# A change to a kernel

A Trainium2 kernel in raw Bass. Each change is traced through the code before it is run; then its result is given, and at the end why.

## The inputs

From the reference program:

~~~python
kernel_name = 'mk_lm_tower_d2_tok_ids512_r4_522131'
~~~

The reference program's inputs, by name, type and shape:

~~~text
x: int32 [64, 256]
L0_tok_weight: float32 [8000, 128]
L0_attn_Wqkv: float32 [384, 128]
L0_attn_temperature: float32 [8, 1, 1]
L0_attn_Wproj: float32 [128, 128]
L0_attn_bproj: float32 [128]
L0_ffn_W_router: float32 [128, 32]
L0_ffn_b_router: float32 [32]
L0_ffn_W_up: float32 [8, 128, 341]
L0_ffn_b_up: float32 [8, 341]
L0_ffn_W_down: float32 [32, 341, 128]
L0_ffn_b_down: float32 [32, 128]
L1_attn_Wq: float32 [128, 1024]
L1_attn_Wk: float32 [128, 1024]
L1_attn_Wv: float32 [128, 1024]
L1_attn_Wo: float32 [1024, 128]
L1_attn_bo: float32 [128]
L1_ffn_gate_w: float32 [128, 8]
L1_ffn_gate_b: float32 [8]
L1_ffn_w1: float32 [8, 128, 256]
L1_ffn_b1: float32 [8, 256]
L1_ffn_w2: float32 [8, 256, 128]
L1_ffn_b2: float32 [8, 128]
~~~

## The kernel

This version passes the check below. Parts that the changes do not touch are left out, as marked.

~~~python
from contextlib import ExitStack
import concourse.bass as bass
from concourse import mybir
F32 = mybir.dt.float32
F16 = mybir.dt.float16
F32R = mybir.dt.float32r
BF16 = mybir.dt.bfloat16
U32 = mybir.dt.uint32
U16 = mybir.dt.uint16
I32 = mybir.dt.int32
ALU = mybir.AluOpType
ACT = mybir.ActivationFunctionType
AX = mybir.AxisListType
P = 128
C = 128
NTOK = 64 * 256
NT = NTOK // P
TG = 4
NG = NT // TG
# ... lines 20 to 41 left out
XW = C + 2
# ... lines 43 to 66 left out
def lm_tower(nc, x, L0_tok_weight, L0_attn_Wqkv, L0_attn_temperature, L0_attn_Wproj, L0_attn_bproj,
# ... lines 68 to 70 left out
    with ExitStack() as ctx:
# ... lines 72 to 142 left out
        before = sb("before", [P, P])
# ... lines 144 to 161 left out
        pc = sb("pc", [P, E0, P])
# ... lines 163 to 192 left out
        bo = sb("bo", [P, C])
        hx = sb("hx", [P, 2, 2, C])
        hb = sb("hb", [P, 2, 2, C])
# ... lines 196 to 215 left out
        which = sb("which", [P, E1])
        beforeb = sb("beforeb", [P, P], BF16)
        onesb = sb("onesb", [P, P], BF16)
        xr4s = [kb[:, o:o + 8 * XW].rearrange("p (k j c) -> p k j c", k=2, j=TG) for o in (0, 1552)]
# ... lines 220 to 269 left out
        zx = junk[:].bitcast(F32).rearrange("p (q j c) -> p q j c", q=2, j=TG)
        h3x = pcf[:, 2048:3072].rearrange("p (q j c) -> p q j c", q=2, j=TG)
        res = pcf[:, 3072:4096].rearrange("p (q j c) -> p q j c", q=2, j=TG)
# ... lines 273 to 356 left out
        hb_ready = sem("hb_ready")
# ... lines 358 to 386 left out
        xn4_ready = sem("xn4_ready")
# ... lines 388 to 396 left out
        twice = sem("twice")
# ... lines 398 to 416 left out
        res_step = sem("res_step")
        res_ready = sem("res_ready")
# ... lines 419 to 462 left out
        def _(sp):
# ... lines 464 to 474 left out
            sp.dma_start(bo[:], L1_attn_bo.partition_broadcast(P)).then_inc(w_c, 16)
# ... lines 476 to 497 left out
            def load_up(u, p):
                sp.dma_start(wup[:, p], L0_ffn_W_up[bass.ds(u, 1)].rearrange("a h f -> (a h) f")).then_inc(wup_in[p], 16)
            def load_down(e, p):
                w = L0_ffn_W_down[bass.ds(e, 1)].rearrange("a f h -> (a f) h")
                sp.dma_start(wdn[:, p, 0:2], w[0:2 * P].rearrange("(k p) h -> p k h", p=P)).then_inc(wdn_in[p], 16)
                sp.dma_start(wdn[0:FCH[2], p, 2], w[2 * P:FF]).then_inc(wdn_in[p], 16)
                sp.dma_start(wdn[FCH[2]:FCH[2] + 1, p, 2], L0_ffn_b_down[bass.ds(e, 1)]).then_inc(wdn_in[p], 16)
            for e in range(2):
                load_up(0, e)
                load_down(e, e)
            def reload(v, last):
                for q in range(2 if last else 4):
                    e, p = 4 * v + q, q % 2
                    sp.wait_ge(dn_mm, e + 1)
                    load_up(v + q // 2, p)
                    load_down(e + 2, p)
            for v in range(0, NU - 1):
                reload(v, False)
            reload(NU - 1, True)
            def load_h2(n, p):
                sp.dma_start(hx[:, p], hbuf_b[bass.ds(n, 1)].rearrange("a p j c -> (a p) j c")).then_inc(h2_in[p], 16)
            for p in range(2):
                sp.wait_ge(added[p], 64 * (E0 // 2))
            for p in range(2):
                load_h2(p, p)
            sp.dma_start(w1s, L1_ffn_w1.rearrange("x h f -> h x f")).then_inc(w_c, 16)
            sp.dma_start(w2s.rearrange("p x (k m) -> p x k m", k=2), L1_ffn_w2.rearrange("x (k p) m -> p x k m", p=P)).then_inc(w_c, 16)
            sp.dma_start(b2s, L1_ffn_b2.partition_broadcast(P)).then_inc(w_c, 16)
            sp.wait_ge(consts4, 10 + 3 * NK)
            for k in range(NK):
                sp.dma_start(spread_rows[BASES[k] + E1 * REGS[k]:BASES[k] + AREAS[k]].rearrange("(j p) c -> p j c", p=P),
                             padrow[:].unsqueeze(1).to_broadcast([P, E1, XW])).then_inc(w_c, 16)
            def make_bundle():
                sp.wait_ge(w_c, 16 * (12 + NK))
                sp.wait_ge(b1_ready, 1)
                place = bundle.rearrange("x p c -> p x c")
                sp.dma_start(place[:, :, 0:F1], w1s).then_inc(bundled, 16)
                sp.dma_start(place[:, :, F1:F1 + 2 * C], w2s).then_inc(bundled, 16)
                sp.dma_start(place[:, :, F1 + 2 * C:F1 + 2 * C + 2], b1T[:]).then_inc(bundled, 16)
                sp.dma_start(place[:, :, F1 + 2 * C + 2:WB], b2s).then_inc(bundled, 16)
            def pad_regions(k):
                g1 = PORTS[k][1]
                sp.wait_ge(table_step, PER_TABLE * k + 1)
                for e in range(E1):
                    end = sp.value_load(ends[0:1, k, e:e + 1], min_val=0, max_val=BASES[k] + E1 * REGS[k] - UT)
                    sp.dma_start(spread_rows[bass.ds(end, UT)], padrow[:]).then_inc(padded, 16)
                sp.wait_ge(bundled, 64)
                sp.wait_ge(padded, 16 * E1 * (k + 1))
                sp.wait_ge(spread, 128 * g1)
                sp.wait_ge(table_ready, k + 1)
            def load_unit(t):
                k = portion_of(t)
                j = t - UNIT0[k]
                if t >= WR:
                    sp.wait_ge(yu_ready, t - WR + 1)
                if t >= XR:
                    sp.wait_ge(z_out[(t - XR) % YR], given(t - XR + 1, (t - XR) % YR))
                r = sp.value_load(unit_r[j:j + 1, k:k + 1], min_val=0, max_val=BASES[k] + AREAS[k] - UT)
                sp.dma_start(xu_at(t), spread_rows[bass.ds(r, UT)]).then_inc(xu_in[t % WR], 16)
                e = sp.value_load(unit_x[j:j + 1, k:k + 1], min_val=0, max_val=E1 - 1)
                sp.dma_start(wu_at(t), bundle[bass.ds(e, 1)].rearrange("a p c -> (a p) c")).then_inc(xu_in[t % WR], 16)
            def load_end(t):
                j = t - END0
                if j >= ER:
                    sp.wait_ge(z_out[(t - ER) % YR], given(t - ER + 1, (t - ER) % YR))
                r = sp.value_load(unit_r[j:j + 1, NK - 1:NK], min_val=0, max_val=BASES[NK - 1] + AREAS[NK - 1] - UT)
                sp.dma_start(xu_at(t), spread_rows[bass.ds(r, UT)]).then_inc(end_in[j % ER], 16)
                if j >= WR and j % 2 == 0:
                    e = sp.value_load(unit_x[j:j + 1, NK - 1:NK], min_val=0, max_val=E1 - 1)
                    sp.dma_start(wu_at(t), bundle[bass.ds(e, 1)].rearrange("a p c -> (a p) c")).then_inc(end_in[j % ER], 16)
            def turn_result(c):
                if c >= 2:
                    sp.wait_ge(res_ready, c - 1)
                    sp.dma_start(out_g[bass.ds(c - 2, 1)].rearrange("a p j c -> (a p) j c"), res[:, c % 2]).then_inc(out_done[c % 2], 16)
                if c < NG:
                    k = portion(c)
                    if c == PORTS[k][0]:
                        for q in range(YR):
                            sp.wait_ge(z_out[q], given(UNIT0[k + 1], q))
                        for q in range(2):
# ... lines 578 to 589 stand in the diff
                    load_h2(n + 2, p)
                if h == O_LAG and n >= 1:
                    store_h(n - 1)
                if u == 2 * H1:
                    make_bundle()
                for k in range(NK):
                    if (i, p, h) == (PORTS[k][1] + 1, 1, 4):
                        pad_regions(k)
                if u + 4 in STEP_AT and STEPS[STEP_AT[u + 4]][0] is not None:
                    load_unit(STEPS[STEP_AT[u + 4]][0])
# ... lines 600 to 605 stand in the diff
            sp.wait_ge(yu_ready, END0)
            sp.wait_ge(head_mm, NB * H1)
            for t in range(UNIT0[NK - 1], UNIT0[NK]):
                load_end(t)
                if t - UNIT0[NK - 1] == 2 * XR and late + 1 < PORTS[NK - 1][0]:
                    turn_result(late + 1)
                if t - UNIT0[NK - 1] == 3 * XR and late + 2 < PORTS[NK - 1][0]:
                    turn_result(late + 2)
            for c in range(PORTS[NK - 1][0], NG + 2):
                turn_result(c)
            for p in range(2):
                sp.wait_ge(out_done[p], 16 * (NG // 2))
        @block.gpsimd
        def _(pool):
            pool.memset(ident[:], 0.0).then_inc(consts, 1)
            pool.memset(ones[:], 1.0).then_inc(consts, 1)
            pool.memset(head[:], 1.0).then_inc(consts, 1)
            pool.memset(vv[:, :, :, C:C + 1], 1.0).then_inc(consts, 1)
            pool.wait_ge(consts, 4)
            pool.affine_select(out=ident[:], in_=ident[:], compare_op=ALU.not_equal, fill=1.0, base=0,
                               pattern=[[-1, P]], channel_multiplier=1).then_inc(consts, 1)
            pool.affine_select(out=head[:], in_=head[:], compare_op=ALU.is_ge, fill=0.0, base=0,
                               pattern=[[1, P]], channel_multiplier=-D0).then_inc(consts, 1)
            pool.wait_ge(consts, 6)
            pool.affine_select(out=head[:], in_=head[:], compare_op=ALU.is_ge, fill=0.0, base=D0 - 1,
                               pattern=[[-1, P]], channel_multiplier=D0).then_inc(consts, 1)
            pool.memset(lanes[:], 0.0).then_inc(consts, 1)
            pool.memset(before[:], 1.0).then_inc(consts, 1)
            pool.memset(ac[:], 1.0).then_inc(consts, 1)
            pool.iota(junkf[:], pattern=[[1, CAP]], base=0, channel_multiplier=0).then_inc(consts, 1)
            pool.iota(slotf[:], pattern=[[P, TG]], base=0, channel_multiplier=1).then_inc(consts, 1)
            pool.iota(tilef[:], pattern=[[0, 1]], base=0, channel_multiplier=P).then_inc(consts, 1)
            pool.wait_ge(consts, 13)
            pool.affine_select(out=before[:], in_=before[:], compare_op=ALU.is_gt, fill=0.0, base=0,
                               pattern=[[1, P]], channel_multiplier=-1).then_inc(consts, 1)
            pool.tensor_copy(slot16[:], junkf[:]).then_inc(consts, 1)
            pool.tensor_copy(slotc[:], slotf[:]).then_inc(consts, 1)
            pool.tensor_copy(tab[:, P:P + 1], tilef[:]).then_inc(consts, 1)
            for k in range(4):
                v = lanes[:].rearrange("p (b m) -> p b m", b=4)
                pool.affine_select(out=v, in_=v, compare_op=ALU.not_equal, fill=1.0, base=-E0 * k,
                                   pattern=[[0, 4], [-1, E0]], channel_multiplier=1).then_inc(lanes_s, 1)
                pool.wait_ge(lanes_s, k + 1)
            pool.iota(whichi[:], pattern=[[1, E1]], base=0, channel_multiplier=0).then_inc(consts4, 1)
            pool.iota(desti[:], pattern=[[1, 2], [2 * P, TG]], base=0, channel_multiplier=2).then_inc(consts4, 1)
            pool.memset(padrow[:, 0:C + 1], 0.0).then_inc(consts4, 1)
            pool.memset(padrow[:, C + 1:XW].bitcast(U32), NOWHERE).then_inc(consts4, 1)
            for k in range(NK):
                pool.iota(row0[:, k], pattern=[[REGS[k], E1]], base=BASES[k], channel_multiplier=0).then_inc(consts4, 1)
                pool.iota(ui[:, k:k + 1], pattern=[[0, 1]], base=BASES[k], channel_multiplier=UT).then_inc(consts4, 1)
            pool.wait_ge(consts4, 4 + 2 * NK)
            pool.tensor_copy(which[:], whichi[:]).then_inc(consts4, 1)
            for k in range(NK):
                pool.tensor_copy(nextrow[:, k], row0[:, k]).then_inc(consts4, 1)
            pool.tensor_copy(row0f[:], row0[:]).then_inc(consts4, 1)
            pool.tensor_copy(dest[:], desti[:]).then_inc(consts4, 1)
            pool.tensor_copy(uf[:], ui[:]).then_inc(consts4, 1)
            pool.tensor_copy(onesb[:], ones[:]).then_inc(consts4, 1)
            pool.tensor_copy(beforeb[:], before[:]).then_inc(consts4, 1)
            pool.memset(causal[:], 0.0).then_inc(consts4, 1)
            pool.tensor_copy(identb[:], ident[:]).then_inc(consts4, 1)
            pool.wait_ge(consts4, 12 + 3 * NK)
            for k in (0, 2):
                pool.affine_select(out=causal[:, k * P:(k + 1) * P], in_=causal[:, k * P:(k + 1) * P], compare_op=ALU.is_ge,
                                   fill=-BIG, base=0, pattern=[[-1, P]], channel_multiplier=1).then_inc(consts4, 1)
            pool.wait_ge(ids_ready, 1)
            def gather(g, w, p):
                q = 2 * w + p
                if g >= 4:
                    pool.wait_ge(gathered[w][p], 64 * (g // 4))
                if g >= 8:
                    pool.wait_ge(h1_ready, g - 7)
                pool.tensor_copy(idst[:, q], ids[:, bass.ds(TG * g, TG)]).then_inc(idst_ready, 1)
                pool.wait_ge(idst_ready, g + 1)
                pool.nop(nofuse=True)
                for j in range(TG):
                    pool.indirect_dma_start(out=xg_at(g)[:, j], out_offset=None, in_=L0_tok_weight,
                                            in_offset=bass.IndirectOffsetOnAxis(ap=idst[:, q, j:j + 1], axis=0))\
                        .then_inc(gathered[w][p], 16)
            def keep_probs(g, p):
                pool.wait_ge(p_ready, g + 1)
                pool.nop(nofuse=True)
                pool.tensor_copy(pa[:, bass.ds(g * TG, TG)], probs_of(p)).then_inc(pa_ready, 1)
            for w in range(2):
                for p in range(2):
                    gather(2 * w + p, w, p)
            def one(v, w):
                i = 2 * v + w
                if within(i + 2):
                    for p in range(2):
                        gather(2 * (i + 2) + p, w, p)
                if within(i - 1):
                    for p in range(2):
                        keep_probs(2 * (i - 1) + p, p)
            rounds(pool, one)
            for p in range(2):
                keep_probs(NG - 2 + p, p)
            def take(e, q):
                p = q % 2
                pool.wait_ge(idx_ready, e + 1)
                pool.nop(nofuse=True)
                for c in range(TG):
                    pool.indirect_dma_start(out=xe[:, p, c], out_offset=None, in_=xrow,
                                            in_offset=bass.IndirectOffsetOnAxis(ap=idx[:, q, c:c + 1], axis=0))\
                        .then_inc(xe_in[p], 16)
            def give(e, p, q):
                pool.wait_ge(ye_ready, e + 1)
                pool.nop(nofuse=True)
                for c in range(TG):
                    pool.indirect_dma_start(out=hbuf, out_offset=bass.IndirectOffsetOnAxis(ap=idx[:, q, c:c + 1], axis=0),
                                            in_=ye[:, p, c], in_offset=None, compute_op=ALU.add).then_inc(added[p], 16)
            for p in range(2):
                pool.wait_ge(stored[p], 16 * NP)
                pool.wait_ge(stored_x[p], 16 * NP)
            take(0, 0)
            take(1, 1)
            def serve(v, last):
                for q in range(4):
                    e, p = 4 * v + q, q % 2
                    if not (last and q >= 2):
                        take(e + 2, (q + 2) % 4)
                    if not (first(v) and q == 0):
                        n = 2 * v + (q + 1) // 2 if q % 2 else 2 * v + q // 2
                        pool.wait_ge(added[1 - p], 64 * n)
                    give(e, p, q)
            serve(0, False)
            for v in range(1, NU - 1):
                serve(v, False)
            serve(NU - 1, True)
# ... lines 735 to 748 stand in the diff
                                        in_=xr4s[g % 2][:, k, j], in_offset=None).then_inc(spread, 16)
            def residual(n):
                i, p = n // 2, n % 2
# ... lines 752 to 759 stand in the diff
                pool.indirect_dma_start(out=zbuf, out_offset=bass.IndirectOffsetOnAxis(
                    ap=xu_at(t)[:, C + 1:XW].bitcast(U32), axis=0), in_=yu[:, t % YR], in_offset=None,
                    bounds_check=2 * NTOK - 1, oob_is_err=False).then_inc(z_out[t % YR], 16)
            def add_rows(c):
# ... lines 764 to 773 stand in the diff
                if h == 0:
                    residual(n)
                if i >= 2 and 1 <= h <= TG:
                    pool.wait_ge(exp_ready, u - 1)
# ... lines 778 to 785 stand in the diff
                    add_residual(RESULT_AT[u - 3])
# ... lines 787 to 793 stand in the diff
            for t in range(UNIT0[NK - 1], UNIT0[NK]):
                give_unit(t)
            for q in range(YR):
                pool.wait_ge(z_out[q], given(UNIT0[NK], q))
        @block.scalar
        def _(act):
            act.wait_ge(consts, 7)
            act.wait_ge(prep_t, 5)
            act.activation(ids[:], bank[0][:, 0:P], ACT.Copy).then_inc(ids_ready, 1)
            act.activation(wqkvT[:], bank[1][:, 0:3 * C], ACT.Copy).then_inc(prep_c, 1)
            act.activation(wprojT[:], bank[2][:, 0:C], ACT.Copy).then_inc(prep_c, 1)
            act.wait_ge(prep_t, 7)
            act.activation(headc[:], bank[3][:, 0:H0], ACT.Copy).then_inc(prep_c, 1)
            act.activation(mtemp[:], bank[4][:, 0:P], ACT.Copy).then_inc(prep_c, 1)
            def normalise(dst, src, a):
                for j in range(TG):
                    ins = act.activation(dst[:, j, 0:C], src[:, j], ACT.Identity, bias=nm[:, a, j:j + 1], scale=rs[:, a, j:j + 1])
                return ins
            def first_norm(g, w, p):
                if not isinstance(g, int) or g >= 2:
                    act.wait_ge(xT_mm, g - 1)
                normalise(xn[:, p], xg_at(g), 2 + p).then_inc(xn_ready, 1)
            def second_norm(g, p, i):
                if not isinstance(g, int) or g >= 2:
                    act.wait_ge(stored_x[p], 16 * i)
                normalise(xr[:, p], h1[:, p], p).then_inc(x2_ready, 1)
            def second_turned(g, p):
                act.wait_ge(x2T_mm, g + 1)
                act.activation(x2T[:, p], bank[4 * p + 3][:, :], ACT.Copy).then_inc(x2T_ready, 1)
            def router_exp(g, p):
                act.wait_ge(lg_sub, g + 1)
                act.activation(lg[:, p], lg[:, p], ACT.Exp).then_inc(lg_exp, 1)
            def probs_turned(g, p):
                act.wait_ge(pT_mm, g + 1)
                act.activation(kb[:, bass.ds(g * P, P)], bank[4 * p + 3][:, 0:P], ACT.Copy).then_inc(pT_ready, 1)
            def one(v, w):
                i = 2 * v + w
                g0, r0 = 2 * i, 2 * (i - 1)
                for p in range(2):
                    act.wait_ge(xT_mm, g0 + p + 1)
                    act.activation(xT[:, p], bank[4 * p][:, :], ACT.Copy).then_inc(xT_ready, 1)
                for p in range(2):
                    for m in range(2):
                        b2 = bank[4 * p + 1 + m][:, :].rearrange("p (j n) -> p j n", j=2)
                        act.wait_ge(kv_mm, 2 * (g0 + p) + m + 1)
                        act.activation(kk[:, p, 2 * m:2 * m + 2], b2[:, :, 0:C], ACT.Relu).then_inc(kv_ready, 1)
                        act.activation(vv[:, p, 2 * m:2 * m + 2, 0:C], b2[:, :, C:2 * C], ACT.Copy).then_inc(kv_ready, 1)
                if within(i - 2):
                    for p in range(2):
                        probs_turned(r0 - 2 + p, p)
                for p in range(2):
                    act.wait_ge(q_mm, g0 + p + 1)
                    act.activation(qT[:, p], bank[4 * p][:, :], ACT.Relu).then_inc(q_ready, 1)
                act.wait_ge(root_ready, i + 2)
                if within(i - 1):
                    for p in range(2):
                        second_norm(r0 + p, p, i - 1)
                if within(i + 1):
                    first_norm(g0 + 2, 1 - w, 0)
                if within(i - 1):
                    for p in range(2):
                        second_turned(r0 + p, p)
                for p in range(2):
                    act.wait_ge(oT_mm, g0 + p + 1)
                    act.activation(oT[:, p], bank[4 * p + 1][:, :], ACT.Copy).then_inc(oT_ready, 1)
                if within(i + 1):
                    first_norm(g0 + 3, 1 - w, 1)
                if within(i - 1):
                    for p in range(2):
                        router_exp(r0 + p, p)
            act.wait_ge(root_ready, 1)
            for p in range(2):
                first_norm(p, 0, p)
            rounds(act, one)
            act.wait_ge(root_ready, NP + 2)
            for p in range(2):
                probs_turned(NG - 4 + p, p)
            for step in (lambda g, p: second_norm(g, p, NP - 1), second_turned, router_exp, probs_turned):
                for p in range(2):
                    step(NG - 2 + p, p)
# ... lines 874 to 1018 left out
        def _(dve):
# ... lines 1020 to 1023 left out
            def stats(src, a, steps):
# ... lines 1025 to 1027 left out
                dve.nop(nofuse=True)
# ... lines 1029 to 1031 left out
            def three_parts(row, out, width):
# ... lines 1033 to 1036 left out
                for k in range(3):
# ... lines 1038 to 1041 left out
                    else:
                        bias.done(dve.scalar_tensor_tensor(out=part, in0=cut, scalar=ident[:, k:k + 1], in1=part, op0=ALU.mult, op1=ALU.add))
# ... lines 1044 to 1046 left out
                bias.done(dve.tensor_copy(out[:].rearrange("p (j c) -> p j c", j=TG), part.unsqueeze(1).to_broadcast([P, TG, width])))
# ... lines 1048 to 1053 left out
            def inv_sqrt(k, steps, v, y, t, h):
                if k != 3:
                    steps.wait()
                if k == 0:
                    ins = dve.tensor_scalar(h, v, EPS, None, ALU.add)
                elif k == 1:
                    ins = dve.tensor_scalar(t.bitcast(U32), h.bitcast(U32), 1, None, ALU.logical_shift_right)
                elif k == 2:
                    ins = dve.tensor_scalar(y.bitcast(I32), t.bitcast(I32), -1.0, float(0x5F3759DF), ALU.mult, ALU.add)
# ... lines 1063 to 1068 left out
                else:
                    ins = dve.scalar_tensor_tensor(out=y, in0=t, scalar=1.5, in1=y, op0=ALU.add, op1=ALU.mult)
# ... lines 1071 to 1087 left out
            def router_max(g, p, steps):
# ... lines 1089 to 1092 left out
                dve.tensor_tensor(lg[:, p], sums, mx[:, p].unsqueeze(2).to_broadcast([P, TG, E0]), ALU.subtract)\
                    .then_inc(lg_sub, 1)
            def router_probs(g, p, steps):
                dve.wait_ge(lg_exp, g + 1)
                steps.done(dve.tensor_reduce(sm[:, p], lg[:, p], AX.X, ALU.add))
# ... lines 1098 to 1102 left out
                dve.tensor_tensor(probs_of(p), lg[:, p], sm[:, p].unsqueeze(2).to_broadcast([P, TG, E0]), ALU.mult)\
# ... lines 1104 to 1108 left out
            def one(v, w):
# ... lines 1110 to 1117 left out
                for p in range(2):
                    s4 = bank[4 * p + 1][:, 0:2 * (C + 1)].rearrange("p (b n) -> p b n", b=2)
                    dve.wait_ge(kvs_mm, g0 + p + 1)
                    dve.tensor_tensor(md[:, p, :, 0:C], s4[:, :, 0:C], mtemp[:].unsqueeze(1).to_broadcast([P, 2, C]), ALU.mult)
                    dve.tensor_tensor(md[:, p, :, C:C + H0], headc[:].unsqueeze(1).to_broadcast([P, 2, H0]),
                                      s4[:, :, C:C + 1].to_broadcast([P, 2, H0]), ALU.mult).then_inc(md_ready, 1)
                for p in range(2):
# ... lines 1125 to 1133 left out
                    for m in range(2):
                        for j in range(2):
                            o5 = ob[m][:, j * (C + H0):j * (C + H0) + C].rearrange("p (h d) -> p h d", h=H0)
                            last = dve.tensor_tensor(oo[:, p, 2 * m + j].rearrange("p (h d) -> p h d", h=H0), o5,
                                                     den[:, p, 2 * m + j].unsqueeze(2).to_broadcast([P, H0, D0]), ALU.mult)
# ... lines 1139 to 1146 left out
                for p in range(2):
# ... lines 1148 to 1151 left out
                    dve.tensor_tensor(h1[:, p], bank[4 * p + 2][:, :].rearrange("p (j c) -> p j c", j=TG), xg_at(g0 + p), ALU.add)\
# ... lines 1153 to 1191 left out
            def add_up(b):
                dve.wait_ge(cnt_mm, b + 1)
                find.done(dve.tensor_reduce(cnt[:], bank[0][:, 0:P], AX.X, ALU.add))
                find.wait()
            def settle(b, bit, k0):
                for k, (c0, c1) in enumerate(PIECES):
                    dve.tensor_scalar(junk[:, c0:c1], half16[:, c0:c1], keep[:, 0:1], cand[:, k0 % 2:k0 % 2 + 1], ALU.subtract, ALU.is_ge)\
                        .then_inc(cnt_ready, 1)
                    if k == 0 and k0 > 0:
                        dve.tensor_tensor(candc[:], keep[:], cand[:, k0 % 2:k0 % 2 + 1], ALU.add).then_inc(cand_ready, 1)
                dve.wait_ge(cand_ready, b + 1)
                after = cand[:, (k0 + 1) % 2:(k0 + 1) % 2 + 1]
                find.done(dve.tensor_scalar(after, candc[:], -0.5 * bit, None, ALU.add))
# ... lines 1205 to 1207 left out
                if bit == 1.0:
                    find.done(dve.tensor_tensor(thr[:], keep[:], after, ALU.add))
# ... lines 1210 to 1214 left out
            dve.tensor_scalar(candc[:], thr[:], 0.5, None, ALU.add).then_inc(cand_ready, 1)
# ... lines 1216 to 1219 left out
            find.done(dve.tensor_scalar(need[:], cnt[:], -1.0, float(CAP - 4 * ATOK), ALU.mult, ALU.add))
# ... lines 1221 to 1238 left out
            find.done(dve.tensor_scalar(quota[:], cnt[:], -1.0, float(CAP), ALU.mult, ALU.add))
# ... lines 1240 to 1247 left out
            def rank(e, n):
# ... lines 1249 to 1252 left out
                dve.tensor_tensor_scan(cum[:, 0], ones[:], sel[:, 0], 0.0, ALU.mult, ALU.add)
                dve.tensor_tensor_scan(cum[:, 1], ones[:], sel[:, 1], 0.0, ALU.mult, ALU.add).then_inc(cum_ready, 1)
            def place(e, n):
# ... lines 1256 to 1259 left out
                n.done(dve.tensor_scalar(edge[:, 0:1], base[:, 1:2], q, base[:, 0:1], ALU.min, ALU.add))
                n.done(dve.tensor_scalar(sel[:, 1], cum[:, 1], base[:, 1:2], q, ALU.add, ALU.min))
                n.wait()
                n.done(dve.scalar_tensor_tensor(out=tab[:, 0:P], in0=cum[:, 0], scalar=base[:, 0:1], in1=sel[:, 1],
                                                op0=ALU.add, op1=ALU.add))
# ... lines 1265 to 1270 left out
            def number(e, q, n, guard):
# ... lines 1272 to 1275 left out
                for c in range(TG):
                    row = bank[5 + c // 2][:, (c % 2) * (P + 1):(c % 2) * (P + 1) + P]
                    ins = dve.tensor_scalar(junk[:, c * P:(c + 1) * P], row, slotc[:, c:c + 1], tbase[:, c:c + 1], ALU.is_le, ALU.add,
# ... lines 1279 to 1291 left out
            def weigh(e, p):
                dve.wait_ge(dn_mm, e + 1)
                dve.tensor_tensor(ye[:, p], bank[4][:, :].rearrange("p (c h) -> p c h", c=TG),
                                  gate[:, p].unsqueeze(2).to_broadcast([P, TG, C]), ALU.mult).then_inc(ye_ready, 1)
# ... lines 1296 to 1325 left out
            def prep_stats(n, p, i):
                n_ = prep_now["steps"] = Steps(dve, prep_step, PREP * n)
                dve.wait_ge(h2_in[p], 16 * (i + 1))
                for j in range(2):
                    n_.done(dve.bn_stats(st3[:, j], hx[:, p, j]))
                n_.wait()
                dve.nop(nofuse=True)
# ... lines 1333 to 1339 left out
            def prep_norm(n, p):
# ... lines 1341 to 1343 left out
                for j in range(2):
                    ins = dve.tensor_scalar(xn3[:, j], hx[:, p, j], mv3[:, j, 0:1], r3[:, 0, j:j + 1], ALU.subtract, ALU.mult)
# ... lines 1346 to 1368 left out
            def gate_stats(g):
# ... lines 1370 to 1375 left out
                dve.nop(nofuse=True)
# ... lines 1377 to 1383 left out
            def gate_norm(g):
# ... lines 1385 to 1388 left out
                for j in range(TG):
                    ins = dve.tensor_scalar(xr4s[g % 2][:, 0, j, 0:C], hh[:, j], mv4[:, j, 0:1], r4[:, 0, j:j + 1], ALU.subtract, ALU.mult)
                ins.then_inc(xn4_ready, 1)
            def gate_logits(g):
                dve.wait_ge(gate_mm, g + 1)
                dve.tensor_tensor(lg4[:], bank[GBANK][:, 0:TG * E1].rearrange("p (j x) -> p j x", j=TG),
                                  gb[:].unsqueeze(1).to_broadcast([P, TG, E1]), ALU.add).then_inc(lg4_ready, 1)
            def gate_top(g):
                n_ = gate_steps["now"]
                dve.wait_ge(lg4_ready, g + 1)
                dve.nop(nofuse=True)
# ... lines 1400 to 1403 left out
                dve.nop(nofuse=True)
# ... lines 1405 to 1408 left out
            def gate_mask(g):
# ... lines 1410 to 1413 left out
                for k in range(2):
                    ins = dve.tensor_tensor(hit[:, k], which[:].unsqueeze(1).to_broadcast([P, TG, E1]),
                                            topf[:, :, k:k + 1].to_broadcast([P, TG, E1]), ALU.is_equal)
                n_.done(ins)
                n_.wait()
                dve.tensor_tensor(mask[:], hit[:, 0], hit[:, 1], ALU.add).then_inc(mask_ready, 1)
            def gate_weights(g):
                n_ = gate_steps["now"]
                dve.wait_ge(gap_exp, g + 1)
                n_.done(dve.tensor_scalar(tw[:, 0], tw[:, 1], 1.0, None, ALU.add))
                xr4 = xr4s[g % 2]
                n_.done(dve.tensor_copy(xr4[:, :, :, C + 1:XW].bitcast(U32).rearrange("p k j a -> p k (j a)"), dest[:]))
                n_.wait()
                n_.done(dve.reciprocal(tw[:, 0], tw[:, 0]))
                n_.done(dve.tensor_scalar(dest[:], dest[:], float(2 * TG * P), None, ALU.add))
# ... lines 1429 to 1431 left out
                n_.done(dve.tensor_copy(xr4[:, :, :, C:C + 1].rearrange("p k j a -> p k (j a)"), tw[:]))
            def gate_place(g):
                n_ = gate_steps["now"]
                dve.wait_ge(rank_mm, g + 1)
                n_.done(dve.tensor_tensor(rk[:], bank[VBANK][:, 0:TG * E1].rearrange("p (j x) -> p j x", j=TG),
                                          nextrow[:, portion(g)].unsqueeze(1).to_broadcast([P, TG, E1]), ALU.add))
                n_.wait()
                dve.tensor_tensor(nextrow[:, portion(g)], nextrow[:, portion(g)], bank[VBANK][:, TG * E1:(TG + 1) * E1], ALU.add).then_inc(rank_read, 1)
# ... lines 1440 to 1443 left out
                n_.done(dve.tensor_reduce(posf[:], posm[:], AX.X, ALU.add))
# ... lines 1445 to 1461 left out
            def finish(n, q, i, p):
                dve.wait_ge(head_mm, H1 * n + H1)
                dve.wait_ge(hb_ready, n + 1)
                if not isinstance(n, int) or n >= 2:
                    dve.wait_ge(h3_out[q], 16 * (i - 1 + p))
                dve.tensor_tensor(h3[:, q], bank[OBANK][:, 0:2 * P].rearrange("p (j c) -> p j c", j=2), hb[:, q], ALU.add)\
                    .then_inc(h3_ready, 1)
            TABLE_PARTS = 7
            def table(k, r):
# ... lines 1471 to 1476 left out
                elif r == 1:
                    n_.done(dve.tensor_scalar(nuni[:], nun[:], float(UT - 1), None, ALU.add))
# ... lines 1479 to 1482 left out
                elif r == 4:
                    n_.done(dve.tensor_tensor_scan(cun[:], ones[:, 0:E1], nun[:], 0.0, ALU.mult, ALU.add))
                    n_.done(dve.tensor_scalar(nun[:], nun[:], -float(UT), float(REGS[k]), ALU.mult, ALU.add))
                elif r == 5:
                    n_.done(dve.tensor_scalar(past[:], cun[:], slotc[:, 0:1], None, ALU.is_le, ALU.add, accum_out=ux[:, 0:1]))
                    n_.wait()
                    n_.done(dve.tensor_tensor(past[:], past[:], nun[:], ALU.mult))
                else:
                    n_.done(dve.tensor_scalar(unit_x[:, k:k + 1], ux[:], float(E1 - 1), None, ALU.min))
                    n_.done(dve.tensor_reduce(ur[:], past[:], AX.X, ALU.add))
                    n_.wait()
                    dve.tensor_tensor(unit_r[:, k:k + 1], uf[:, k:k + 1], ur[:], ALU.add).then_inc(table_ready, 1)
                    assert n_.n == PER_TABLE
            def unit_out(c):
# ... lines 1497 to 1502 left out
                dve.nop(nofuse=True)
                dve.scalar_tensor_tensor(out=yu[:, down % YR], in0=wu_at(down)[:, F1 + 2 * C + 2:WB],
                                         scalar=xu_at(down)[:, C:C + 1], in1=yw[:, down % 2], op0=ALU.mult, op1=ALU.add)\
                    .then_inc(yu_ready, 1)
            def slots(i, last):
                for p in range(2):
                    n = 2 * i + p
                    for h in range(H1):
                        u = H1 * n + h
                        if h in (1, 2, 3) and not (last and p == 1):
                            root = [prep_root, 5 * (h - 1), 1, 1]
                        elif p == 0 and h in (6, 7) and there(i - 1):
                            root = [gate_root, 7 * (h - 6), 1, 2]
                        else:
                            root = [None, 0, 0, 0]
                        def root_step(root=root):
                            for _ in range(root[2]):
                                root[0](root[1])
                                root[1] += 1
                            root[2], root[3] = root[3], root[2]
                        if (p, h) == (1, 7) and there(i - 1):
                            gate_place(i - 1)
                        if (p, h) == (1, 3) and there(i - 1):
                            gate_logits(i - 1)
                        root_step()
                        if there(u - N_LAG):
                            inverses(u - N_LAG, (h - N_LAG) % H1)
                        if there(u - S_LAG):
                            maxima(u - S_LAG, (h - S_LAG) % H1)
                        root_step()
                        if there(u - N_LAG):
                            norm_first(u - N_LAG, (h - N_LAG) % H1)
                        root_step()
                        if there(u - N_LAG):
                            norm_rest(u - N_LAG, (h - N_LAG) % H1)
                        root_step()
                        if there(u - T_LAG):
                            turn(u - T_LAG, (h - T_LAG) % H1)
                        root_step()
                        if h == 0 and not (last and p == 1):
                            prep_stats(n + 1, 1 - p, i + p)
                        if h == 3 and not (last and p == 1):
                            prep_norm(n + 1, 1 - p)
                        if h == 6 and not (last and p == 1):
                            split(n + 1, 1 - p)
                        if h == O_LAG - 1 and there(u - O_LAG):
                            finish(n - 1, 1 - p, i, p)
                        if (p, h) in GATE_SLOTS and there(i - 1):
                            GATE_SLOTS[p, h](i - 1)
                        if u - 1 in STEP_AT:
                            unit_out(STEP_AT[u - 1])
                        for k in range(NK):
                            if i == PORTS[k][1] + 1 and p == 0 and h < TABLE_PARTS:
                                table(k, h)
            split(0, 0)
            GATE_SLOTS = {(0, 5): gate_stats, (0, 7): gate_norm, (1, 4): gate_top,
                          (1, 5): gate_mask, (1, 6): gate_weights}
            slots(0, False)
            slots(1, False)
            for i in range(2, NB // 2 - 1):
                slots(i, False)
            slots(NB // 2 - 1, True)
            U = NB * H1
            inverses(U - 2, H1 - 2)
            maxima(U - 1, H1 - 1)
            norm_first(U - 2, H1 - 2)
            norm_rest(U - 2, H1 - 2)
            turn(U - 4, H1 - 4)
            inverses(U - 1, H1 - 1)
            norm_first(U - 1, H1 - 1)
            norm_rest(U - 1, H1 - 1)
            turn(U - 3, H1 - 3)
            turn(U - 2, H1 - 2)
            turn(U - 1, H1 - 1)
            finish(NB - 1, 1, NB // 2, 0)
            gate_stats(NG - 1)
            for k in range(ROOT):
                gate_root(k)
            gate_norm(NG - 1)
            gate_logits(NG - 1)
            gate_top(NG - 1)
            gate_mask(NG - 1)
            gate_weights(NG - 1)
            gate_place(NG - 1)
            for r in range(TABLE_PARTS):
# ... lines 1588 to 1593 stand in the diff
                dve.tensor_tensor(res[:, p], zx[:, p, :, 0:C], zx[:, p, :, C:2 * C], ALU.add).then_inc(res_step, 1)
                dve.wait_ge(res_step, c + 1)
                dve.tensor_tensor(res[:, p], res[:, p], h3x[:, p], ALU.add).then_inc(res_ready, 1)
            late = len(RESULT_AT)
            for c in range(INSIDE, len(STEPS)):
                unit_out(c)
                for r in range(3):
                    if c - INSIDE == (4, 27, 38)[r] and late + r < PORTS[NK - 1][0]:
                        results(late + r)
            for c in range(PORTS[NK - 1][0], NG):
                results(c)
        @block.tensor
        def _(pe):
            pe.wait_ge(consts, 7)
            pe.wait_ge(w_in, 16 * 7)
            pe.wait_ge(prep_c, 2)
            pe.transpose(bank[0][:, 0:P], idrowf[:], ident[:]).then_inc(prep_t, 1)
            for k in range(3):
                pe.transpose(bank[1][:, k * P:(k + 1) * P], wqkv_n[:, k], ident[:]).then_inc(prep_t, 1)
            pe.transpose(bank[2][:, 0:P], wproj_n[:], ident[:]).then_inc(prep_t, 1)
            pe.transpose(bank[3][:, 0:H0], head[:], ident[0:H0, 0:H0]).then_inc(prep_t, 1)
            pe.matmul(bank[4][:, 0:P], headt[:], head[:], start=True, stop=True).then_inc(prep_t, 1)
            pe.wait_ge(prep_c, 6)
            pe.wait_ge(bias_step, BIAS_STEPS)
            pe.wait_ge(consts4, 11 + 3 * NK)
            def second_turn(g, p):
                pe.wait_ge(x2_ready, g + 1)
                if not isinstance(g, int) or g >= 2:
                    pe.wait_ge(pT_ready, g - 1)
                for j in range(TG):
                    ins = pe.transpose(bank[4 * p + 3][:, j * P:(j + 1) * P], xr[:, p, j, 0:C], ident[:])
                ins.then_inc(x2T_mm, 1)
            def logits(g, p):
                pe.wait_ge(x2T_ready, g + 1)
                pe.matmul(bank[4 * p + 3][:, 0:TG * E0], onesb[:], brout3[:], start=True, stop=False, skip_group_check=True)
                for j in range(TG):
                    ins = pe.matmul(bank[4 * p + 3][:, j * E0:(j + 1) * E0], x2T[:, p, j * P:(j + 1) * P], wrout[:],
                                    start=False, stop=True, skip_group_check=True)
                ins.then_inc(lg_mm, 1)
            def turn_probs(g, p):
                pe.wait_ge(pa_ready, g + 1)
                pe.transpose(bank[4 * p + 3][:, 0:P], pa[:, g * TG:(g + 1) * TG].rearrange("p j e -> p (j e)"), ident[:]).then_inc(pT_mm, 1)
            def one(v, w):
                i = 2 * v + w
                g0, r0 = 2 * i, 2 * (i - 1)
                for p in range(2):
                    pe.wait_ge(xn_ready, g0 + p + 1)
                    for j in range(TG):
                        ins = pe.transpose(bank[4 * p][:, j * P:(j + 1) * P], xn[:, p, j], ident[:])
                    ins.then_inc(xT_mm, 1)
                for p in range(2):
                    pe.wait_ge(xT_ready, g0 + p + 1)
                    if within(i - 1):
                        pe.wait_ge(h1_ready, r0 + p + 1)
                    for m in range(2):
                        for j in range(2):
                            t = 2 * m + j
                            ins = pe.matmul(bank[4 * p + 1 + m][:, j * 2 * C:(j + 1) * 2 * C], xT[:, p, t * P:(t + 1) * P],
                                            wqkvT[:, C:3 * C], start=True, stop=True)
                        ins.then_inc(kv_mm, 1)
                if within(i - 2):
                    for p in range(2):
                        turn_probs(r0 - 2 + p, p)
                for p in range(2):
                    pe.matmul(bank[4 * p][:, :], wqkvT[:, 0:C], xT[:, p], start=True, stop=True).then_inc(q_mm, 1)
                for p in range(2):
                    pe.wait_ge(kv_ready, 4 * (g0 + p) + 4)
                    for b in range(2):
                        for j in range(2):
                            ins = pe.matmul(bank[4 * p + 1][:, b * (C + 1):(b + 1) * (C + 1)], kk[:, p, 2 * b + j],
                                            vv[:, p, 2 * b + j], start=(j == 0), stop=(j == 1))
                    ins.then_inc(kvs_mm, 1)
                for p in range(2):
                    pe.wait_ge(q_ready, g0 + p + 1)
                    pe.wait_ge(md_ready, g0 + p + 1)
                    for m in range(2):
                        for j in range(2):
                            t = 2 * m + j
                            ins = pe.matmul(bank[4 * p + 2 * m][:, j * (C + H0):(j + 1) * (C + H0)], qT[:, p, t * P:(t + 1) * P],
                                            md[:, p, m], start=True, stop=True)
# ... lines 1674 to 1915 left out
            def gate_turn(g):
                pe.wait_ge(xn4_ready, g + 1)
                for j in range(TG):
                    ins = pe.transpose(bank[GBANK][:, j * P:(j + 1) * P], xr4s[g % 2][:, 0, j, 0:C], ident[:])
# ... lines 1920 to 1981 left out
~~~

## The check

Each version is built for the chip and then run in the instruction-level simulator with its race detector on. The run must end, and the outputs must be finite and agree with the reference within bounds. A version can fail by a data race, a semaphore race, a deadlock, NaN or inf, wrong values, a read of memory that it has not written, or a refusal by the build. The simulator fills memory that was never written with NaN and refuses most reads of bytes that still belong to an earlier tile. The race detector takes semaphore waits and drains, with what follows from them, as order. Queue order serves between TensorE's matmuls and transposes, except in the row-tile case below; on another engine it does not order a compute instruction's write after an earlier compute instruction's read, whatever the distance. It also counts as data races, when nothing orders them, two engines on one PSUM bank and 32-partition quadrant, reads included; two matmuls from different row tiles of one tiling mode into one bank and quadrant; and two Pool instructions in which different Q7 cores both read or both write the same 16 partitions, the cores being counted from each operand's start partition. A wait on an engine's compute instruction covers its earlier compute instructions. Most reads of SBUF or PSUM bytes last written under another tensor's name are refused, padding included.

## Change 1, to the kernel above

~~~diff
--- before.py
+++ after.py
@@ -578,12 +578,17 @@
                             sp.wait_ge(h3_out[q], 16 * PORTS[k][1])
                     sp.dma_start(zx[:, c % 2], zbuf_g[bass.ds(c, 1)].rearrange("a p j c -> (a p) j c")).then_inc(z_in[c % 2], 16)
                     sp.dma_start(h3x[:, c % 2], h3buf_g[bass.ds(c, 1)].rearrange("a p j c -> (a p) j c")).then_inc(z_in[c % 2], 16)
+            def double(g):
+                sp.wait_ge(xn4_ready, g + 1)
+                sp.dma_start(xr4s[g % 2][:, 1, :, 0:C], xr4s[g % 2][:, 0, :, 0:C]).then_inc(twice, 16)
             def store_h(n):
                 sp.wait_ge(h3_ready, n + 1)
                 sp.dma_start(h3buf_b[bass.ds(n, 1)].rearrange("a p j c -> (a p) j c"), h3[:, n % 2]).then_inc(h3_out[n % 2], 16)
             for u in range(NB * H1):
                 n, h = u // H1, u % H1
                 i, p = n // 2, n % 2
+                if (p, h) == (1, 0) and 1 <= i <= NG:
+                    double(i - 1)
                 if h == 1 and n + 2 < NB:
                     sp.wait_ge(hb_ready, n + 1)
                     sp.wait_ge(xn3_ready, n + 1)
@@ -600,6 +605,7 @@
                 if u in RESULT_AT:
                     turn_result(RESULT_AT[u])
             store_h(NB - 1)
+            double(NG - 1)
             late = len(RESULT_AT)
             turn_result(late)
             pad_regions(NK - 1)
@@ -735,14 +741,9 @@
             for p in range(2):
                 pool.wait_ge(added[p], 64 * (E0 // 2))
             pool.wait_ge(w_c, 16 * 9)
-            def double(g):
-                xr4 = xr4s[g % 2]
-                pool.wait_ge(xn4_ready, g + 1)
-                pool.nop(nofuse=True)
-                pool.tensor_copy(xr4[:, 1, :, 0:C], xr4[:, 0, :, 0:C]).then_inc(twice, 1)
             def scatter(g, k, j):
                 if k == 0 and j == 0:
-                    pool.wait_ge(twice, g + 1)
+                    pool.wait_ge(twice, 16 * (g + 1))
                     pool.wait_ge(pos_ready, g + 1)
                 pool.nop(nofuse=True)
                 pool.indirect_dma_start(out=spread_rows, out_offset=bass.IndirectOffsetOnAxis(ap=pos[:, k, j:j + 1], axis=0),
@@ -752,8 +753,9 @@
                 pool.wait_ge(h2_in[p], 16 * (i + 1))
                 if n >= 2:
                     pool.wait_ge(h3_ready, n - 1)
-                pool.tensor_tensor(hb[:, p], hx[:, p], bo[:].unsqueeze(1).to_broadcast([P, 2, C]), ALU.add)\
-                    .then_inc(hb_ready, 1)
+                for j in range(2):
+                    ins = pool.tensor_tensor(hb[:, p, j], hx[:, p, j], bo[:], ALU.add)
+                ins.then_inc(hb_ready, 1)
             def give_unit(t):
                 pool.wait_ge(yu_ready, t + 1)
                 pool.nop(nofuse=True)
@@ -764,10 +766,14 @@
                 pool.wait_ge(z_in[c % 2], 32 * (c // 2 + 1))
                 if c >= 2:
                     pool.wait_ge(out_done[c % 2], 16 * (c // 2))
-                pool.tensor_tensor(res[:, c % 2], zx[:, c % 2, :, 0:C], zx[:, c % 2, :, C:2 * C], ALU.add).then_inc(res_step, 1)
+                for j in range(TG):
+                    ins = pool.tensor_tensor(res[:, c % 2, j], zx[:, c % 2, j, 0:C], zx[:, c % 2, j, C:2 * C], ALU.add)
+                ins.then_inc(res_step, 1)
             def add_residual(c):
                 pool.wait_ge(res_step, c + 1)
-                pool.tensor_tensor(res[:, c % 2], res[:, c % 2], h3x[:, c % 2], ALU.add).then_inc(res_ready, 1)
+                for j in range(TG):
+                    ins = pool.tensor_tensor(res[:, c % 2, j], res[:, c % 2, j], h3x[:, c % 2, j], ALU.add)
+                ins.then_inc(res_ready, 1)
             for u in range(NB * H1):
                 n, h = u // H1, u % H1
                 i, p = n // 2, n % 2
@@ -778,8 +784,6 @@
                     scatter(i - 2, p, h - 1)
                 if u - 2 in STEP_AT and STEPS[STEP_AT[u - 2]][2] is not None:
                     give_unit(STEPS[STEP_AT[u - 2]][2])
-                if (p, h) == (1, 0) and i >= 1:
-                    double(i - 1)
                 if u - 2 in RESULT_AT:
                     add_rows(RESULT_AT[u - 2])
                 if u - 3 in RESULT_AT:
@@ -787,7 +791,6 @@
             for k in range(2):
                 for j in range(TG):
                     scatter(NG - 2, k, j)
-            double(NG - 1)
             for k in range(2):
                 for j in range(TG):
                     scatter(NG - 1, k, j)
@@ -1588,6 +1591,7 @@
                 table(NK - 1, r)
             def results(c):
                 p = c % 2
+                dve.wait_ge(res_ready, c)
                 dve.wait_ge(z_in[p], 32 * (c // 2 + 1))
                 if c >= 2:
                     dve.wait_ge(out_done[p], 16 * (c // 2))
~~~

### Trace

1. Hunks, in order.
- SP gains `double(g)`: it waits `xn4_ready >= g + 1`, then copies `xr4s[g % 2]` half 0 to half 1, columns 0:C, by DMA, `twice += 16`.
- The SP loop calls `double(i - 1)` at (p, h) == (1, 0); the SP tail calls `double(NG - 1)` after `store_h(NB - 1)`.
- Pool loses its `double` (wait, nop, copy, `twice += 1`) and both calls; `scatter` now waits `twice >= 16 * (g + 1)`.
- `residual` becomes two Pool adds on `hb`, `hx`, `bo`, with `hb_ready` on the last.
- `add_rows` and `add_residual` become four adds each on `res`, `zx`, `h3x`, with the increment on the last.
- DVE `results(c)` gains `dve.wait_ge(res_ready, c)`.

2. DMA operands. For each partition the source is 4 runs of 128 fp32 with pitch XW = 130, and the destination is the same shape at k = 1. Dim 0 holds the 128 partitions, the last dim is contiguous, and there is no cast, so an HWDGE queue may carry it. The DMA page of the Trainium skill gives k = 16 engines for 128 partitions; the increment of 16 is legal. Operands are sound.

3. Who writes the source? `gate_norm(g)` on DVE writes `xr4s[g % 2][:, 0, j, 0:C]` for j = 0..3, with `xn4_ready` on the last. SP waits for g + 1, which covers all four. `gate_weights(g)` writes columns C and C+1 of both halves, disjoint from 0:C. The names are views of `kb` before and after.

4. Could the DMA overwrite half 1 while `scatter(g - 2)` reads it? The guard for `gate_norm(g)` over half 0 sits in lines 1385 to 1388, left out, and that for `pos` in the left-out lines of `gate_place`. The old Pool copy was itself not ordered after indirect DMA reads by its queue, so it needed that same chain through `xn4_ready`; SP takes the same wait. The printed wait carries over whatever order reached the old copy through DVE. No new fault is visible here.

5. Pool arithmetic. `residual(n)`: j = 0, 1 write `hb[:, p, 0]` and `hb[:, p, 1]`; each reads `bo[:]`, [P, C], matching shapes. All operands start at partition 0, so each core stays on its own 16 partitions. A wait on the last instruction covers the earlier one. `add_rows` writes four [P, C] slices, then `res_step`; `add_residual(c)` waits `res_step >= c + 1`, so the in-place second add follows all four. All closed.

6. New DVE wait. Pool serves c below `late`; DVE's first `results(late)` waits `res_ready >= late`, which Pool's `add_residual` calls supply. Then each `results(c)` produces c + 1 for the next. Values 0..c match, with no cycle.

7. Does the SP wait make a deadlock? For i = 1, SP at u = 24 waits `xn4_ready >= 1`, produced by DVE `gate_norm(0)` at slot (0, 7), u = 23. SP has by then run the iterations through u = 23, including `load_h2` at h = 1 two blocks ahead. For i = 31, SP at u = 504 waits 31... the call is `double(30)`, so the value is 31, from DVE u = 503. In the tail `double(31)` waits 32 from DVE's tail `gate_norm(31)`, which needs `finish(NB - 1)` and not a later SP DMA that is printed. Pool's `scatter(31)` follows `scatter(30)`. `pad_regions(k)` at (g1 + 1, 1, 4) needs scatter g1 - 1, whose double SP issued one i earlier. No cycle in the printed lines.

8. Is `twice` safe as one semaphore for a stream of DMAs? Issue points: `double(0)` at i = 1, (1, 0), u = 24; `double(1)` at i = 2, (1, 0), u = 40. The only printed wait is in `scatter`: `scatter(0, 0, 0)` on Pool at i = 2, p = 0, h = 1, u = 33, for 16. SP never waits `twice`. The question is what makes `double(0)` complete before `double(1)` starts to increment.

9. Candidates for that order.
- SP at u = 33 waits `hb_ready >= 5`, given by Pool `residual(4)` at Pool u = 32, which precedes `scatter(0, 0, 0)`.
- `store_h(3)` waits `h3_ready >= 4`; `finish(3)` needs `hb_ready >= 4`, earlier still.
- `double(1)` waits `xn4_ready >= 2`, from `gate_norm(1)` at DVE u = 39. It writes the other slot, `xr4s[1]`; nothing scattered from that slot yet, so a reuse guard has nothing to wait for.
- `gate_place(0)` at DVE u = 31 can depend only on scatters before group 0.
- SP queue order alone does not give it: the DMA page states that completion is not FIFO per issuing engine.
So no printed wait on `twice` leads from the end of `double(0)` to the issue of `double(1)`.

10. Consequence, by hand. If Pool is behind at u = 33 and nothing orders `double(1)` after `double(0)`, `double(0)` may have given some of its 16 and `double(1)` the rest; `twice >= 16` then passes with parts of `xr4s[0]` half 1 not landed. The DMA page warns of this: two DMAs in flight sharing one semaphore let the later one's engine completions fill the count. A middle trip, g = 14: `double(14)` at i = 15, `double(15)` at i = 16, wait for 240. A guard on slot reuse for `gate_norm(15)` implies scatter 13, hence `twice` 224, not 240. The last trip: `double(30)` at u = 504, `double(31)` in the tail after `gate_norm(31)`, while Pool's wait for 496 comes in `scatter(30)` after its loop. Same question.

11. Before the change the increments came from one in-order Pool queue, with the wait on that queue too, so the question did not arise. Other streams in this kernel split by parity: `h2_in[p]`, `h3_out[q]`, `z_in[c % 2]`, `out_done[c % 2]`. `twice` is the lone new DMA stream, and it is not split by parity. The lines of `gate_norm` and of the `sem` helper are left out; a wait there that implied scatter g before `gate_norm(g + 1)` would close it, but the two slots give no reason for one.

12. Weighing. Operands, data order, Pool splits and the DVE wait close; no deadlock appears. The open fault is the pair of DMA increments on `twice`, for which this trace found no order, against Pool's wait. It would be present from the first pair (g = 0, 1), and a detector of semaphore order should meet it there, even if the timing leaves the values right. The forecast is a semaphore race.

Verdict before the run: it fails with a semaphore race (chance of passing: 27 in 100).

### Result

The version passed the check. It also gave the right result on a Trainium2 chip.

## Why change 1 passed

A near version failed with a data race:

~~~text
RaceCondition: Single-core race (core 0)
READ(pc) without proper synchronization with prior op WRITE(pc) which is Pool instruction #1281, but this READ is only synchronized with Pool instructions through #1280. The current op is SDMA packets on HWDGE queue of SP (qSPDynamicHW) engines 0,1,2,3,4,5,6,7,8,9,10,11,12,13,14,15 (#975 on engine 0).
Prior Instruction I-14039 :  PL TensorTensor wait:S[res_step]>=23 out=[dt.float32@pc_set+3072:[[4096, 128], [1, 128]]] in=[dt.float32@pc_set+3072:[[4096, 128], [1, 128]], dt.float32@pc_set+2048:[[4096, 128], [1, 128]]] op=AluOpType.add 
[cut]
~~~

From that version to this one:

~~~diff
--- before.py
+++ after.py
@@ -1592,4 +1592,5 @@
             def results(c):
                 p = c % 2
+                dve.wait_ge(res_ready, c)
                 dve.wait_ge(z_in[p], 32 * (c // 2 + 1))
                 if c >= 2:
~~~

`res_ready` has two producers, Pool's `add_residual` and DVE's `results`. SP's `turn_result(c)` waits `sp.wait_ge(res_ready, c - 1)` before it stores `res[:, c % 2]`. That count proves row group c - 2 finished only if each later increment is ordered after that wait or after the c - 1 increments that it counts.

The near version lacked `dve.wait_ge(res_ready, c)`. Its message names a Pool add with `wait:S[res_step]>=23`, hence `add_residual(22)`, and `pc` offset 3072, hence `res[:, 0, 0]`. The reader is an SP DMA, likely `turn_result(24)`, which waits `res_ready >= 23`. Likely 22 Pool increments plus DVE's from `results(23)` met it. DVE's `dve.wait_ge(res_step, c + 1)`, here 24, covers Pool only through `add_rows(22)`. That fits "through #1280", with #1281 the first residual add.

With the new line, `results(23)` waits for 23 increments, which only Pool's c = 0 to 22 can supply. The increment is on the last of four adds, and a wait on it covers the earlier three. DVE's increment is then the 24th.

The deciding rule comes from the code: a shared count names its producer when each increment that the wait does not count is ordered after the wait or after the increments that it counts. The starting kernel lacks this wait too. There Pool's last `double` copy follows its last residual add, and Pool's wait for that copy on `twice` covers the add before Pool issues its last `give_unit` DMAs, whose `z_out` counts SP waits for in `load_end`.

The trace in hindsight. Steps 8 to 12 made a semaphore race of `.then_inc(twice, 16)`. Step 9 found no printed order from `double(0)` to `double(1)`, and step 12 turned that into the forecast. The check reported nothing there. The review did not work out which order or which rule of the detector let it pass. The DMA page's warning about two in-flight DMAs sharing a semaphore still stands, and one right chip result does not prove that order. The step should have kept the suspicion apart from the likely outcome.

Step 6 did reach `dve.wait_ge(res_ready, c)`, but tested it only for a cycle. It did not ask what SP's `sp.wait_ge(res_ready, c - 1)` would mean without it. Setting DVE's `res_step` wait beside Pool's `add_rows` and `add_residual` shows that this wait does not order DVE after the last residual add. Step 11 compared `twice` only with other DMA streams and did not look at compute semaphores with two producers. The handover of `res_ready` from Pool to DVE was the one that a run exposed. The slot numbers and the values 240, 224 and 496 recount correctly.

To carry over. When two engines increment one semaphore in turn and a third counts it, check at the handover that the second engine's increments are ordered after the first engine's final increment, or after the third engine's wait that counts it. A wait on an earlier step's semaphore, such as `res_step`, does not cover it.
